# Starting the phase semaphores at one and shifting the waits on them to match, in both attention phases

A Trainium2 kernel in raw Bass, reviewed for correctness before it was run.

## The reference

~~~python
import numpy as np
import jax
import jax.numpy as jnp
def _softmax(x, axis=-1):
    return jax.nn.softmax(x, axis=axis)
def _gelu(x):
    return jax.nn.gelu(x, approximate=True)
def _silu(x):
    return jax.nn.silu(x)
def _sigmoid(x):
    return jax.nn.sigmoid(x)
def _layernorm(x, axis=-1, eps=1e-05):
    m = jnp.mean(x, axis=axis, keepdims=True)
    v = jnp.var(x, axis=axis, keepdims=True)
    return (x - m) / jnp.sqrt(v + eps)
def _scatter_add(tgt, idx, src, axis=0):
    return tgt.at[idx].add(src)
def _segment_sum(src, seg, n):
    return jax.ops.segment_sum(src, seg, n)
kernel_name = 'mk_prb_d1_jaxref_r8_bf357b'
def setup_inputs(seed: int=0):
    np.random.seed(seed)
    _w = jnp.asarray
    def _L0_attn_setup():
        import jax, jax.numpy as jnp
        import numpy as np
        D_MODEL = 128
        N_HEAD = 16
        D_HEAD = D_MODEL // N_HEAD
        N_CTX = 256
        ROPE_BASE = 10000.0
        SCALE = 1
        def _rope_cache(seq_len, d_head, dtype=jnp.float32):
            inv_freq = 1.0 / ROPE_BASE ** (jnp.arange(0, d_head, 2, dtype=jnp.float32) / d_head)
            t = jnp.arange(seq_len, dtype=jnp.float32)
            freqs = jnp.outer(t, inv_freq)
            emb = jnp.concatenate([freqs, freqs], -1)
            cos = jnp.cos(emb)[None, :, None, :].astype(dtype)
            sin = jnp.sin(emb)[None, :, None, :].astype(dtype)
            return (cos, sin)
        def _apply_rope(x, cos, sin):
            x_even = x[..., 0::2]
            x_odd = x[..., 1::2]
            x_rot = jnp.stack([-x_odd, x_even], axis=-1).reshape(x.shape)
            return x * cos + x_rot * sin
        def _rmsnorm(x, w):
            eps = jnp.finfo(x.dtype).eps
            var = jnp.mean(jnp.square(x), axis=-1, keepdims=True)
            return x * jax.lax.rsqrt(var + eps) * w
        key = jax.random.key(seed)
        ks = jax.random.split(key, 9)
        B, S = (2, N_CTX)
        x = jax.random.normal(ks[0], (B, S, D_MODEL), jnp.float32)
        s = 0.02
        Wq = jax.random.normal(ks[1], (D_MODEL, D_MODEL), jnp.float32) * s
        bq = jax.random.normal(ks[2], (D_MODEL,), jnp.float32) * s
        Wk = jax.random.normal(ks[3], (D_MODEL, D_MODEL), jnp.float32) * s
        bk = jax.random.normal(ks[4], (D_MODEL,), jnp.float32) * s
        Wv = jax.random.normal(ks[5], (D_MODEL, D_MODEL), jnp.float32) * s
        bv = jax.random.normal(ks[6], (D_MODEL,), jnp.float32) * s
        Wo = jax.random.normal(ks[7], (D_MODEL, D_MODEL), jnp.float32) * s
        norm_w = jnp.ones((D_HEAD,), jnp.float32)
        return {'x': x, 'Wq': Wq, 'bq': bq, 'Wk': Wk, 'bk': bk, 'Wv': Wv, 'bv': bv, 'Wo': Wo, 'norm_w': norm_w}
    _L0_attn_in = _L0_attn_setup()
    def _L0_ffn_setup():
        import jax, jax.numpy as jnp
        import numpy as np
        D = 128
        H = 4
        HD = D // H
        E = 8
        FF = 512
        CAP_FACTOR = 1.0
        def _ln(x, g, b, eps=1e-05):
            mu = jnp.mean(x, -1, keepdims=True)
            v = jnp.mean((x - mu) ** 2, -1, keepdims=True)
            return (x - mu) * jax.lax.rsqrt(v + eps) * g + b
        def _mha(x, w, b, ow, ob):
            L, N, _ = x.shape
            qkv = x @ w.T + b
            q, k, v = jnp.split(qkv, 3, axis=-1)
            rh = lambda t: t.reshape(L, N, H, HD).transpose(1, 2, 0, 3)
            q, k, v = (rh(q), rh(k), rh(v))
            scores = jnp.einsum('nhld,nhmd->nhlm', q, k) / np.float32(np.sqrt(HD))
            attn = jax.nn.softmax(scores, axis=-1)
            o = jnp.einsum('nhlm,nhmd->nhld', attn, v).transpose(2, 0, 1, 3).reshape(L, N, D)
            return o @ ow.T + ob
        def _moe(x, wg, w1, b1, w2, b2):
            L, N, _ = x.shape
            S = L * N
            cap = int(CAP_FACTOR * S) // E
            xf = x.reshape(S, D)
            gates = jax.nn.softmax(xf @ wg, axis=-1)
            idx = jnp.argmax(gates, axis=-1)
            mask1 = jax.nn.one_hot(idx, E, dtype=x.dtype)
            loc = jnp.sum((jnp.cumsum(mask1, 0) - 1.0) * mask1, -1).astype(jnp.int32)
            keep = loc < cap
            gate_val = jnp.take_along_axis(gates, idx[:, None], -1)[:, 0]
            slot = jnp.where(keep, idx.astype(jnp.int32) * cap + loc, E * cap)
            disp = jnp.zeros((E * cap, D), x.dtype).at[slot].set(xf, mode='drop')
            disp = disp.reshape(E, cap, D)
            h = jnp.einsum('ecd,edf->ecf', disp, w1) + b1[:, None, :]
            y = (jnp.einsum('ecf,efd->ecd', h, w2) + b2[:, None, :]).reshape(E * cap, D)
            out = jnp.where(keep[:, None], gate_val[:, None] * y[jnp.minimum(slot, E * cap - 1)], 0.0)
            return out.reshape(L, N, D)
        key = jax.random.key(seed)
        ks = jax.random.split(key, 8)
        L, N = (128, 16)
        s = 0.02
        return {'x': jax.random.normal(ks[0], (L, N, D), jnp.float32), 'in_proj_w': jax.random.normal(ks[1], (3 * D, D), jnp.float32) * s, 'in_proj_b': jnp.zeros((3 * D,), jnp.float32), 'out_proj_w': jax.random.normal(ks[2], (D, D), jnp.float32) * s, 'out_proj_b': jnp.zeros((D,), jnp.float32), 'ln1_g': jnp.ones((D,), jnp.float32), 'ln1_b': jnp.zeros((D,), jnp.float32), 'ln2_g': jnp.ones((D,), jnp.float32), 'ln2_b': jnp.zeros((D,), jnp.float32), 'wg': jax.random.normal(ks[3], (D, E), jnp.float32) * s, 'w1': jax.random.normal(ks[4], (E, D, FF), jnp.float32) * s, 'b1': jnp.zeros((E, FF), jnp.float32), 'w2': jax.random.normal(ks[5], (E, FF, D), jnp.float32) * s, 'b2': jnp.zeros((E, D), jnp.float32)}
    _L0_ffn_in = _L0_ffn_setup()
    _d = {'L0_attn_x': _L0_attn_in['x'], 'L0_attn_Wq': _L0_attn_in['Wq'], 'L0_attn_bq': _L0_attn_in['bq'], 'L0_attn_Wk': _L0_attn_in['Wk'], 'L0_attn_bk': _L0_attn_in['bk'], 'L0_attn_Wv': _L0_attn_in['Wv'], 'L0_attn_bv': _L0_attn_in['bv'], 'L0_attn_Wo': _L0_attn_in['Wo'], 'L0_attn_norm_w': _L0_attn_in['norm_w'], 'L0_ffn_in_proj_w': _L0_ffn_in['in_proj_w'], 'L0_ffn_in_proj_b': _L0_ffn_in['in_proj_b'], 'L0_ffn_out_proj_w': _L0_ffn_in['out_proj_w'], 'L0_ffn_out_proj_b': _L0_ffn_in['out_proj_b'], 'L0_ffn_ln1_g': _L0_ffn_in['ln1_g'], 'L0_ffn_ln1_b': _L0_ffn_in['ln1_b'], 'L0_ffn_ln2_g': _L0_ffn_in['ln2_g'], 'L0_ffn_ln2_b': _L0_ffn_in['ln2_b'], 'L0_ffn_wg': _L0_ffn_in['wg'], 'L0_ffn_w1': _L0_ffn_in['w1'], 'L0_ffn_b1': _L0_ffn_in['b1'], 'L0_ffn_w2': _L0_ffn_in['w2'], 'L0_ffn_b2': _L0_ffn_in['b2']}
    _x0 = _d['L0_attn_x']
    _d['L0_attn_x'] = jax.random.normal(jax.random.fold_in(jax.random.key(seed), 1), (16, 512, 128), dtype=_x0.dtype)
    del _x0
    return _d
def reference(L0_attn_x, L0_attn_Wq, L0_attn_bq, L0_attn_Wk, L0_attn_bk, L0_attn_Wv, L0_attn_bv, L0_attn_Wo, L0_attn_norm_w, L0_ffn_in_proj_w, L0_ffn_in_proj_b, L0_ffn_out_proj_w, L0_ffn_out_proj_b, L0_ffn_ln1_g, L0_ffn_ln1_b, L0_ffn_ln2_g, L0_ffn_ln2_b, L0_ffn_wg, L0_ffn_w1, L0_ffn_b1, L0_ffn_w2, L0_ffn_b2):
    def _L0_attn_ref(x, Wq, bq, Wk, bk, Wv, bv, Wo, norm_w):
        import jax, jax.numpy as jnp
        import numpy as np
        D_MODEL = 128
        N_HEAD = 16
        D_HEAD = D_MODEL // N_HEAD
        N_CTX = 256
        ROPE_BASE = 10000.0
        SCALE = 1
        def _rope_cache(seq_len, d_head, dtype=jnp.float32):
            inv_freq = 1.0 / ROPE_BASE ** (jnp.arange(0, d_head, 2, dtype=jnp.float32) / d_head)
            t = jnp.arange(seq_len, dtype=jnp.float32)
            freqs = jnp.outer(t, inv_freq)
            emb = jnp.concatenate([freqs, freqs], -1)
            cos = jnp.cos(emb)[None, :, None, :].astype(dtype)
            sin = jnp.sin(emb)[None, :, None, :].astype(dtype)
            return (cos, sin)
        def _apply_rope(x, cos, sin):
            x_even = x[..., 0::2]
            x_odd = x[..., 1::2]
            x_rot = jnp.stack([-x_odd, x_even], axis=-1).reshape(x.shape)
            return x * cos + x_rot * sin
        def _rmsnorm(x, w):
            eps = jnp.finfo(x.dtype).eps
            var = jnp.mean(jnp.square(x), axis=-1, keepdims=True)
            return x * jax.lax.rsqrt(var + eps) * w
        B, S, _ = x.shape
        split = lambda t: t.reshape(B, S, N_HEAD, D_HEAD)
        q = split(x @ Wq.T + bq)
        k = split(x @ Wk.T + bk)
        v = split(x @ Wv.T + bv)
        cos, sin = _rope_cache(S, D_HEAD, x.dtype)
        q = _apply_rope(_rmsnorm(q, norm_w), cos, sin)
        k = _apply_rope(_rmsnorm(k, norm_w), cos, sin)
        scores = jnp.einsum('bqhd,bkhd->bhqk', q, k)
        causal = jnp.tril(jnp.ones((S, S), x.dtype))
        pattern = jnp.square(scores / D_HEAD) * causal
        z = jnp.einsum('bhqk,bkhd->bqhd', pattern, v).reshape(B, S, D_MODEL)
        return x + z @ Wo.T * SCALE
    def _L0_ffn_ref(x, in_proj_w, in_proj_b, out_proj_w, out_proj_b, ln1_g, ln1_b, ln2_g, ln2_b, wg, w1, b1, w2, b2):
        import jax, jax.numpy as jnp
        import numpy as np
        D = 128
        H = 4
        HD = D // H
        E = 8
        FF = 512
        CAP_FACTOR = 1.0
        def _ln(x, g, b, eps=1e-05):
            mu = jnp.mean(x, -1, keepdims=True)
            v = jnp.mean((x - mu) ** 2, -1, keepdims=True)
            return (x - mu) * jax.lax.rsqrt(v + eps) * g + b
        def _mha(x, w, b, ow, ob):
            L, N, _ = x.shape
            qkv = x @ w.T + b
            q, k, v = jnp.split(qkv, 3, axis=-1)
            rh = lambda t: t.reshape(L, N, H, HD).transpose(1, 2, 0, 3)
            q, k, v = (rh(q), rh(k), rh(v))
            scores = jnp.einsum('nhld,nhmd->nhlm', q, k) / np.float32(np.sqrt(HD))
            attn = jax.nn.softmax(scores, axis=-1)
            o = jnp.einsum('nhlm,nhmd->nhld', attn, v).transpose(2, 0, 1, 3).reshape(L, N, D)
            return o @ ow.T + ob
        def _moe(x, wg, w1, b1, w2, b2):
            L, N, _ = x.shape
            S = L * N
            cap = int(CAP_FACTOR * S) // E
            xf = x.reshape(S, D)
            gates = jax.nn.softmax(xf @ wg, axis=-1)
            idx = jnp.argmax(gates, axis=-1)
            mask1 = jax.nn.one_hot(idx, E, dtype=x.dtype)
            loc = jnp.sum((jnp.cumsum(mask1, 0) - 1.0) * mask1, -1).astype(jnp.int32)
            keep = loc < cap
            gate_val = jnp.take_along_axis(gates, idx[:, None], -1)[:, 0]
            slot = jnp.where(keep, idx.astype(jnp.int32) * cap + loc, E * cap)
            disp = jnp.zeros((E * cap, D), x.dtype).at[slot].set(xf, mode='drop')
            disp = disp.reshape(E, cap, D)
            h = jnp.einsum('ecd,edf->ecf', disp, w1) + b1[:, None, :]
            y = (jnp.einsum('ecf,efd->ecd', h, w2) + b2[:, None, :]).reshape(E * cap, D)
            out = jnp.where(keep[:, None], gate_val[:, None] * y[jnp.minimum(slot, E * cap - 1)], 0.0)
            return out.reshape(L, N, D)
        y1 = _ln(x + _mha(x, in_proj_w, in_proj_b, out_proj_w, out_proj_b), ln1_g, ln1_b)
        y2 = _ln(y1 + _moe(y1, wg, w1, b1, w2, b2), ln2_g, ln2_b)
        return y2
    x = L0_attn_x
    xn = _layernorm(x, axis=-1)
    x = x + _L0_attn_ref(xn, L0_attn_Wq, L0_attn_bq, L0_attn_Wk, L0_attn_bk, L0_attn_Wv, L0_attn_bv, L0_attn_Wo, L0_attn_norm_w) + _L0_ffn_ref(xn, L0_ffn_in_proj_w, L0_ffn_in_proj_b, L0_ffn_out_proj_w, L0_ffn_out_proj_b, L0_ffn_ln1_g, L0_ffn_ln1_b, L0_ffn_ln2_g, L0_ffn_ln2_b, L0_ffn_wg, L0_ffn_w1, L0_ffn_b1, L0_ffn_w2, L0_ffn_b2)
    return x
_drawn_inputs = setup_inputs
def setup_inputs(seed=0):
    import zlib
    import numpy as np
    out = dict(_drawn_inputs(seed))
    spreads = {'L0_attn_norm_w': (1.0, 0.2),
     'L0_ffn_in_proj_b': (0.0, 0.8),
     'L0_ffn_out_proj_b': (0.0, 0.1),
     'L0_ffn_ln1_g': (1.0, 0.2),
     'L0_ffn_ln1_b': (0.0, 0.1),
     'L0_ffn_ln2_g': (1.0, 0.2),
     'L0_ffn_ln2_b': (0.0, 0.1),
     'L0_ffn_b1': (0.0, 0.8),
     'L0_ffn_b2': (0.0, 0.8)}
    factors = {'L0_attn_bq': 5.955,
     'L0_attn_bk': 5.098,
     'L0_ffn_in_proj_w': 8.0,
     'L0_ffn_out_proj_w': 6.519,
     'L0_ffn_wg': 7.555,
     'L0_ffn_w1': 8.0,
     'L0_ffn_w2': 8.0}
    for name, (base, spread) in spreads.items():
        noise = np.random.default_rng([zlib.crc32(name.encode()), seed]).standard_normal(out[name].shape)
        drawn = base * np.exp(spread * noise) if base else spread * noise
        out[name] = jnp.asarray(drawn.astype(out[name].dtype))
    for name, factor in factors.items():
        out[name] = (out[name] * factor).astype(out[name].dtype)
    return out
~~~

## The kernel before

This version passed the check below.

Parts that the change does not touch are left out, as marked.

~~~python
from contextlib import ExitStack
import numpy as np
import concourse.bass as bass
from concourse import mybir
ALU = mybir.AluOpType
ACT = mybir.ActivationFunctionType
F32 = mybir.dt.float32
BF16 = mybir.dt.bfloat16
AX = mybir.AxisListType.X
P = 128
D = 128
LB, NS = 16, 512
TT = 4
NB = LB * NS // (TT * P)
HA, DA = 16, 8
HB, DB = 4, 32
GA = 4
OFF = 5
FB = HA * OFF * DA // P
E, FF = 8, 512
CAP = LB * NS // E
LN_EPS = 1e-5
RMS_EPS = float(np.finfo(np.float32).eps)
NEG = -1e30
class Batch:
    def __init__(self, i, off):
        self.i, self.off = i, off
    def next(self):
        return Batch(self.i, self.off + 1)
    def prev(self):
        return Batch(self.i, self.off - 1)
    @property
    def number(self):
        return self.i * 2 + self.off
    @property
    def parity(self):
        return self.off % 2
class Signal:
    def __init__(self, sem, per, before=0):
        self.sem, self.per, self.before = sem, per, before
def after(eng, sig, b, n=None):
    n = sig.per if n is None else n
    const = b.off * sig.per + n + sig.before
    if isinstance(b.i, int):
        value = b.i * 2 * sig.per + const
        if value > 0:
            eng.wait_ge(sig.sem, value)
    else:
        assert const >= 0, "a wait below zero"
        eng.wait_ge(sig.sem, b.i * (2 * sig.per) + const)
def after_alone(eng, sig, b, n, alone):
    after(eng, sig, b, n)
    eng.sem_inc(alone, 1)
def build(nc, t):
    x, out = t["x"], t["out"]
    ctx = ExitStack()
    with ctx:
        def sb(name, shape, dt=F32):
            return ctx.enter_context(nc.sbuf_tensor(name, shape, dt))
        bank = [ctx.enter_context(nc.psum_tensor(f"bank{i}", [P, 512], F32)) for i in range(8)]
        ident = sb("ident", [P, P])
        wqkvT = sb("wqkvT", [P, 3 * D])
        woT = sb("woT", [P, D])
        ipT = sb("ipT", [P, 3 * D])
        opT = sb("opT", [P, D])
        mexp = sb("mexp", [P, E * D])
        cpad = sb("cpad", [TT * E, TT, D])
        wg = sb("wg", [P, E])
        bqkv = sb("bqkv", [P, 3 * D])
        bcol = sb("bcol", [P, 3])
        pbias = sb("pbias", [P, D])
        ln = sb("ln", [P, 4, D])
        nw = sb("nw", [P, DA])
        rope = sb("rope", [P, 2, TT, DA])
        featw = sb("featw", [P, FB, D])
        jmask = sb("jmask", [P, GA])
        blockmask = sb("blockmask", [P, 32])
        upper = sb("upper", [P, P], BF16)
        ones = sb("ones", [P, P], BF16)
        first = sb("first", [P, E])
        mhalf = sb("mhalf", [P, TT])
        lneps = sb("lneps", [P, TT])
        tmask = sb("tmask", [TT * E, TT])
        eps = sb("eps", [P, 1])
        carry = sb("carry", [P, E])
        y1_dram = t["y1"]
        setup(nc, t, bank, locals())
        softmax_attention(nc, t, bank, locals())
        squared_attention_and_experts(nc, t, bank, locals())
def setup(nc, t, bank, m):
    opT, mexp, cpad, rope, nw, tmask = m["opT"], m["mexp"], m["cpad"], m["rope"], m["nw"], m["tmask"]
    FC = FF // P
    ctx = ExitStack()
    with ctx:
        def sb(name, shape, dt=F32):
            return ctx.enter_context(nc.sbuf_tensor(name, shape, dt))
        def sem(name):
            return ctx.enter_context(nc.semaphore(name))
# ... lines 99 to 109 left out
        small_loads = []
        fills, zeroed, rope_ready, bvrep_ready, b1pad_ready, pb_full, pb_ready = (
            sem(n) for n in ("fills", "zeroed", "rope_ready", "bvrep_ready", "b1pad_ready", "pb_full", "pb_ready"))
        m_full, m_read, c_full, c_ready, cpad_ready = (
            sem(n) for n in ("m_full", "m_read", "c_full", "c_ready", "cpad_ready"))
# ... lines 115 to 125 left out
        @block.sync
        def _(sp):
            for e in range(0, E, 4):
                sp.dma_start(w1T[:, e:e + 4], t["w1T"][:, e:e + 4]).then_inc(experts_loaded, 16)
                sp.dma_start(w2[:, e:e + 4], t["w2"][:, e:e + 4]).then_inc(experts_loaded, 16)
        @block.scalar
        def _(act):
# ... lines 133 to 135 left out
        def _(pool):
            nc.gpsimd.memset(b1pad[:], 0.0).then_inc(zeroed, 1)
            nc.gpsimd.memset(m["ones"][:], 1.0).then_inc(fills, 1)
            nc.gpsimd.memset(m["mhalf"][:], -0.5).then_inc(fills, 1)
# ... lines 140 to 143 left out
        def _(dve):
# ... lines 145 to 147 left out
            nc.vector.tensor_scalar(bvrep[:], onesf[:], m["bcol"][:, 2:3], None, ALU.mult).then_inc(bvrep_ready, 1)
            dve.wait_ge(zeroed, 1)
            for e in range(E):
                nc.vector.tensor_copy(b1pad[:, e, :, e::E], b1T[:, e, :].unsqueeze(2).broadcast_to([P, FC, TT])).then_inc(b1pad_ready, 1)
# ... lines 152 to 188 left out
def softmax_attention(nc, t, bank, m):
# ... lines 190 to 193 left out
    with ctx:
        def sb(name, shape, dt=F32):
            return ctx.enter_context(nc.sbuf_tensor(name, shape, dt))
        def sig(name, per=1):
            return Signal(ctx.enter_context(nc.semaphore(name)), per)
# ... lines 199 to 204 left out
        xT = [sb(f"xT{i}", [P, TT * P]) for i in two]
        qT = sb("qT", [P, TT * P])
        kTm = sb("kTm", [P, HB, TT * P])
        v = [sb(f"v{i}", [P, TT, D]) for i in two]
        sc = sb("sc", [P, TT * HB, 32])
        mx = sb("mx", [P, TT * HB])
        ex = sb("ex", [P, TT * HB, 32])
        sm = sb("sm", [P, TT * HB])
        rs = sb("rs", [P, TT * HB])
        pr = sb("pr", [P, TT * HB, 32])
        pT = sb("pT", [P, TT * HB, P])
        oT = sb("oT", [P, TT * P])
        y = sb("y", [P, TT, D])
        stats1 = sb("stats1", [P, TT, 6])
        mv1 = sb("mv1", [P, TT, 2])
        rstd1 = sb("rstd1", [P, TT])
        yn = sb("yn", [P, TT, D])
        yg = sb("yg", [P, TT, D])
        y1 = [sb(f"y1_{i}", [P, TT, D]) for i in two]
        x_loaded = [Signal(ctx.enter_context(nc.semaphore(f"a_x_loaded{i}")), 0) for i in two]
        stored = [Signal(ctx.enter_context(nc.semaphore(f"a_y1_stored{i}")), 0) for i in two]
        zeroed = sig("a_zeroed")
        alone = ctx.enter_context(nc.semaphore("a_alone"))
        s = {n: sig("a_" + n, per) for n, per in dict(
            stats=TT, mv=TT, veps=1, rstd=1, xn=TT, xT_full=1, xT=1, q_full=1, q=1, k_full=1, k=HB, v_full=1, v=1,
            sc_full=1, sc=1, mx=1, sub=1, ex=1, sm=1, rs=1, pr=1, pT=TT, o_full=1, o=1, y_full=1, y=1,
            stats1=TT, mv1=TT, veps1=1, rstd1=1, yn=TT, yg=1, y1=1).items()}
        xv = x.rearrange("l (g t n) d -> g n l t d", t=TT, n=8)
        yv = y1_dram.rearrange("l (g t n) d -> g n l t d", t=TT, n=8)
        B_XT, B_Q, B_K, B_V, B_S, B_O, B_Y = bank[0:7]
        block = ctx.enter_context(nc.Block())
        @block.sync
        def _(sp):
            def load(b, wait=True):
                if wait:
                    after(sp, s["xn"], b.prev().prev())
                for n in range(8):
                    sp.dma_start(xs[b.parity][16 * n:16 * n + 16, :, :], xv[b.number, n]).then_inc(x_loaded[b.parity].sem, 16)
            def store(b):
                after(sp, s["y1"], b)
                for n in range(8):
                    sp.dma_start(yv[b.number, n], y1[b.parity][16 * n:16 * n + 16, :, :]).then_inc(stored[b.parity].sem, 16)
            for o in two:
                load(Batch(0, o), wait=False)
            with sp.Fori(0, NB // 2 - 1) as i:
                for o in two:
                    load(Batch(i, o + 2))
                    store(Batch(i, o))
            for o in two:
                store(Batch(NB // 2 - 1, o))
            for o in two:
                sp.wait_ge(stored[o].sem, 128 * (NB // 2))
        @block.tensor
        def _(pe):
            def project(b):
                after(pe, s["xn"], b)
                after(pe, s["xT"], b.prev())
                for c in range(TT):
                    last = nc.tensor.transpose(B_XT[:, c * P:(c + 1) * P], xn[:, c, :], ident[:])
                last.then_inc(s["xT_full"].sem, 1)
                after(pe, s["xT"], b)
                after(pe, s["q"], b.prev())
                nc.tensor.matmul(B_Q[:], ipT[:, 0:D], xT[b.parity][:], start=True, stop=True).then_inc(s["q_full"].sem, 1)
                after(pe, s["k"], b.prev())
                nc.tensor.matmul(B_K[:], ipT[:, D:2 * D], xT[b.parity][:], start=True, stop=True).then_inc(s["k_full"].sem, 1)
                after(pe, s["v"], b.prev())
                for c in range(TT):
                    last = nc.tensor.matmul(B_V[:, c * D:(c + 1) * D], xT[b.parity][:, c * P:(c + 1) * P],
                                            ipT[:, 2 * D:3 * D], start=True, stop=True)
                last.then_inc(s["v_full"].sem, 1)
            def scores(b):
                after(pe, s["q"], b)
                after(pe, s["k"], b)
                after(pe, s["sc"], b.prev())
                for c in range(TT):
                    for k in range(4):
                        a = c * P + 32 * k
                        last = nc.tensor.matmul(B_S[32 * k:32 * k + 32, c * P:(c + 1) * P], qT[:, a:a + 32],
                                                kTm[:, :, a:a + 32], start=True, stop=True)
                last.then_inc(s["sc_full"].sem, 1)
            def values(b):
                after(pe, s["v"], b)
                after(pe, s["pT"], b)
                after(pe, s["o"], b.prev())
                for c in range(TT):
                    for h in range(HB):
                        last = nc.tensor.matmul(B_O[32 * h:32 * h + 32, c * P:(c + 1) * P], v[b.parity][:, c, 32 * h:32 * h + 32],
                                                pT[:, c * HB + h, :], start=True, stop=True)
                last.then_inc(s["o_full"].sem, 1)
            def output(b):
                after(pe, s["o"], b)
                after(pe, s["y"], b.prev())
                for c in range(TT):
                    nc.tensor.matmul(B_Y[:, c * D:(c + 1) * D], oT[:, c * P:(c + 1) * P], opT[:], start=True, stop=False)
                    last = nc.tensor.matmul(B_Y[:, c * D:(c + 1) * D], xT[b.parity][:, c * P:(c + 1) * P], ident[:],
                                            start=False, stop=True)
                last.then_inc(s["y_full"].sem, 1)
            def body(b):
                scores(b)
                project(b.next())
                values(b)
                output(b)
            project(Batch(0, 0))
            with pe.Fori(0, NB // 2 - 1) as i:
                for o in two:
                    body(Batch(i, o))
            body(Batch(NB // 2 - 1, 0))
            last_b = Batch(NB // 2 - 1, 1)
            scores(last_b)
            values(last_b)
            output(last_b)
        @block.scalar
        def _(act):
            def project(b):
# ... lines 319 to 324 left out
                after(act, s["k_full"], b)
                after(act, zeroed, Batch(0, 0), 1)
                for h in range(HB):
                    r = slice(32 * h, 32 * h + 32)
# ... lines 329 to 332 left out
            def exps(b):
                after(act, s["sub"], b)
                after(act, s["pr"], b.prev())
                nc.scalar.activation(ex[:].rearrange("p a k -> p (a k)"), sc[:].rearrange("p a k -> p (a k)"), ACT.Exp).then_inc(s["ex"].sem, 1)
            def outs(b):
                after(act, s["o_full"], b)
                after(act, s["y_full"], b.prev())
                nc.scalar.activation(oT[:], B_O[:], ACT.Copy).then_inc(s["o"].sem, 1)
            project(Batch(0, 0))
            with act.Fori(0, NB // 2 - 1) as i:
                for o in two:
                    b = Batch(i, o)
                    exps(b)
                    project(b.next())
                    outs(b)
            b = Batch(NB // 2 - 1, 0)
            exps(b)
            project(b.next())
            outs(b)
            exps(b.next())
            outs(b.next())
        @block.gpsimd
        def _(pool):
# ... lines 356 to 375 left out
            nc.gpsimd.memset(kTm[:], 0.0)
            nc.gpsimd.memset(pT[:], 0.0).then_inc(zeroed.sem, 1)
            norm_rstd(Batch(0, 0))
            with pool.Fori(0, NB // 2 - 1) as i:
                for o in two:
                    b = Batch(i, o)
# ... lines 382 to 384 left out
                    gain(b)
            b = Batch(NB // 2 - 1, 0)
            norm_rstd(b.next())
            for b in (b, b.next()):
# ... lines 389 to 392 left out
        def _(dve):
            def norm_stats(b):
                dve.wait_ge(x_loaded[b.parity].sem, b.i * 128 + 128 * (b.off // 2 + 1))
                after(dve, s["rstd"], b.prev())
                for c in range(TT):
# ... lines 398 to 408 left out
            def softmax_top(b):
                after(dve, s["sc_full"], b)
                after(dve, s["ex"], b.prev())
                nc.vector.scalar_tensor_tensor(out=sc[:], in0=B_S[:].rearrange("p (a k) -> p a k", k=32), scalar=float(DB) ** -0.5,
                                               in1=blockmask[:].unsqueeze(1).broadcast_to([P, TT * HB, 32]),
                                               op0=ALU.mult, op1=ALU.add).then_inc(s["sc"].sem, 1)
                after(dve, s["sc"], b)
                nc.vector.tensor_reduce(mx[:], sc[:], AX, ALU.max).then_inc(s["mx"].sem, 1)
                after(dve, s["mx"], b)
                nc.vector.tensor_tensor(sc[:], sc[:], mx[:].unsqueeze(2).broadcast_to([P, TT * HB, 32]), ALU.subtract).then_inc(s["sub"].sem, 1)
            def softmax_sum(b):
                after(dve, s["ex"], b)
                nc.vector.tensor_reduce(sm[:], ex[:], AX, ALU.add).then_inc(s["sm"].sem, 1)
                after(dve, s["sm"], b)
                after(dve, s["pr"], b.prev())
                nc.vector.reciprocal(rs[:], sm[:]).then_inc(s["rs"].sem, 1)
            def turn(b):
                after(dve, s["pr"], b)
                after(dve, s["o_full"], b.prev())
                for k in range(4):
                    r = slice(32 * k, 32 * k + 32)
                    nc.vector.transpose(pT[r, :, r], pr[r, :, :]).then_inc(s["pT"].sem, 1)
            def residual(b):
                after(dve, s["y_full"], b)
                after(dve, s["yn"], b.prev())
                nc.vector.tensor_tensor(y[:], B_Y[:].rearrange("p (t d) -> p t d", t=TT),
                                        pbias[:].unsqueeze(1).broadcast_to([P, TT, D]), ALU.add).then_inc(s["y"].sem, 1)
                after(dve, s["y"], b)
                after(dve, s["rstd1"], b.prev())
                for c in range(TT):
                    nc.vector.bn_stats(stats1[:, c, :], y[:, c, :]).then_inc(s["stats1"].sem, 1)
                after_alone(dve, s["stats1"], b, None, alone)
                for c in range(TT):
                    nc.vector.bn_aggr(mv1[:, c, :], stats1[:, c, :]).then_inc(s["mv1"].sem, 1)
            def norm1(b):
                after(dve, s["rstd1"], b)
                after(dve, s["yg"], b.prev())
                for c in range(TT):
                    nc.vector.tensor_scalar(yn[:, c, :], y[:, c, :], mv1[:, c, 0:1], rstd1[:, c:c + 1],
                                            ALU.subtract, ALU.mult).then_inc(s["yn"].sem, 1)
            def shift(b):
                after(dve, s["yg"], b)
                done = b.i * 128 + 128 * (b.off // 2)
                if not isinstance(b.i, int) or done > 0:
                    dve.wait_ge(stored[b.parity].sem, done)
                nc.vector.tensor_tensor(y1[b.parity][:], yg[:], ln[:, 1, :].unsqueeze(1).broadcast_to([P, TT, D]), ALU.add).then_inc(s["y1"].sem, 1)
            after(dve, zeroed, Batch(0, 0), 1)
            norm_stats(Batch(0, 0))
            norm(Batch(0, 0))
            def body(b, more=True):
                if more:
                    norm_stats(b.next())
                softmax_top(b)
                if more:
                    norm(b.next())
                softmax_sum(b)
                turn(b)
                residual(b)
                norm1(b)
                shift(b)
            with dve.Fori(0, NB // 2 - 1) as i:
                for o in two:
                    body(Batch(i, o))
            body(Batch(NB // 2 - 1, 0))
            body(Batch(NB // 2 - 1, 1), more=False)
def squared_attention_and_experts(nc, t, bank, m):
    ident, wqkvT, woT, mexp, cpad, wg, bqkv, ln, rope, featw, jmask = (
        m[k] for k in ("ident", "wqkvT", "woT", "mexp", "cpad", "wg", "bqkv", "ln", "rope", "featw", "jmask"))
    upper, ones, first, mhalf, lneps, eps, carry = (m[k] for k in ("upper", "ones", "first", "mhalf", "lneps", "eps", "carry"))
    x, y1_dram, out = t["x"], t["y1"], t["out"]
    H2 = 2 * HA
    W = OFF * DA
    ctx = ExitStack()
    with ctx:
        def sb(name, shape, dt=F32):
            return ctx.enter_context(nc.sbuf_tensor(name, shape, dt))
        def sem(name):
            return ctx.enter_context(nc.semaphore(name))
        two = range(2)
        xs = [sb(f"b_xs{i}", [P, TT, D]) for i in two]
        y1 = [sb(f"b_y1_{i}", [P, TT, D]) for i in two]
        stats, mv, rstd = sb("b_stats", [P, TT, 6]), sb("b_mv", [P, TT, 2]), sb("b_rstd", [P, TT])
        xn = sb("b_xn", [P, TT, D])
        res = [sb(f"res{i}", [P, TT, D]) for i in two]
        xT = sb("b_xT", [P, TT * P])
        qkv = [sb(f"qkv{i}", [P, TT, 3 * D]) for i in two]
        vm = [sb(f"vm{i}", [P, TT, HA, 32]) for i in two]
        sq = sb("sq", [P, TT, H2, DA])
        ms, lnv, r0, va, ra, rb, rc, rr = (sb(n, [P, TT, H2]) for n in ("ms", "lnv", "r0", "va", "ra", "rb", "rc", "rr"))
        qn = sb("qn", [P, TT, H2, DA])
        t1 = sb("t1", [P, TT, H2, DA])
        t2 = sb("t2", [P, TT, H2, DA])
        qr = sb("qr", [P, TT, 2 * D])
        qd = [sb(f"qd{i}", [P, TT, H2, DA + OFF - 1]) for i in two]
        qm = [sb(f"qm{i}", [P, GA, TT * P]) for i in two]
        kg = [sb(f"kg{i}", [P, GA, TT * P]) for i in two]
        fk = [sb(f"fk{i}", [P, HA, OFF, DA]) for i in two]
        fq = [sb(f"fq{i}", [P, HA, OFF, DA]) for i in two]
        fqT = [sb(f"fqT{i}", [P, FB, P]) for i in two]
        state = [sb(f"state{i}", [P, FB, D]) for i in two]
        pat = [sb(f"pat{i}", [P, HA, P]) for i in two]
        zT = sb("zT", [P, P])
        y1T = sb("y1T", [P, TT * P])
        lg = sb("lg", [P, TT, E])
        top = sb("top", [P, TT])
        sh = sb("sh", [P, TT, E])
        ge = sb("ge", [P, TT, E])
        gs = sb("gs", [P, TT])
        gr = sb("gr", [P, TT])
        pick = sb("pick", [P, TT, E])
        best = sb("best", [P, TT])
        oh = sb("oh", [P, TT, E])
        ohb = sb("ohb", [P, TT, E], BF16)
        loc = sb("loc", [P, TT, E])
        keep = sb("keep", [P, TT, E])
        w = sb("w", [P, TT, E])
        wT = sb("wT", [TT * E, P])
        acc = [sb(f"acc{i}", [P, TT, D]) for i in two]
        stats2, mv2, rstd2 = sb("stats2", [P, TT, 6]), sb("mv2", [P, TT, 2]), sb("rstd2", [P, TT])
        z = sb("z", [P, TT, D])
        zg = sb("zg", [P, TT, D])
        zr = sb("zr", [P, TT, D])
        outs = [sb(f"outs{i}", [P, TT, D]) for i in two]
        S_BANKS, G_BANKS, ST_A, ST_B, B_Z, B_OUT = bank[0:2], bank[2:4], bank[4], bank[5], bank[6], bank[7]
        x_loaded = [sem(f"b_x_loaded{i}") for i in two]
        y_loaded = [sem(f"b_y_loaded{i}") for i in two]
        stored = [sem(f"b_stored{i}") for i in two]
        passed = sem("passed")
        zeroed = Signal(sem("b_zeroed"), 1)
        alone = sem("b_alone")
        s = {n: Signal(sem("b_" + n), per) for n, per in dict(
            stats=TT, mv=TT, veps=1, rstd=1, xn=TT, xxn=1, res=1, xT=1, qkv=TT, qkv_used=1, vm=TT, sq=1, ms=1, lnv=1, r0=1,
            va=1, ra=1, rb=1, rc=1, rr=1, qn=1, t1=TT, t2=2, qr=1, qd=2, qm=GA, kg=GA, q_used=1,
            fk=TT - 1, fq=TT - 1, fqT=2 * (TT - 1), st_full=TT - 1, state=2 * (TT - 1),
            s_full=HA, pat=HA, masked=HA, z_full=TT, z=TT, o_full=TT, y1T=1, lg=1, top=1, sh=1, ge=1, gs=1, gr=1,
            pick=1, best=1, oh=1, ohb=1, loc=1, keep=1, w=1, carry=1, wT=1, acc=TT * E, ym=1,
            stats2=TT, mv2=TT, veps2=1, rstd2=1, z2=TT, zg=1, zr=1, outs=1).items()}
        NEXT = ["xT'", "qkv'0", "qkv'1", "qkv'2", "qkv'3", "q'", "k'"]
        TURNS = ["fq1a", "fq1b", "xT'", "fq2a", "fq2b", "qkv'0", "qkv'1", "qkv'2", "qkv'3", "fq3a", "fq3b",
                 "y1T", "lg", "rank", "wT", "q'", "k'"] + [f"y{c}{h}" for c in range(TT) for h in "ab"] + ["bias"]
        LAST = [n for n in TURNS if n not in NEXT]
        MOVED = {"xT'": ("xT", 1, 1), "q'": ("qm", GA, 1), "k'": ("kg", GA, 1), "y1T": ("y1T", 1, 0), "lg": ("lg", 1, 0),
                 "rank": ("carry", 1, 0), "wT": ("wT", 1, 0), "bias": ("ym", 1, 0)}
        MOVED.update({f"qkv'{c}": ("qkv", c + 1, 1) for c in range(TT)})
        MOVED.update({f"fq{c}{h}": ("fqT", 2 * c - 1 + (h == "b"), 0) for c in range(1, TT) for h in "ab"})
        MOVED.update({f"y{c}{h}": ("acc", E * c + E // 2 * (1 + (h == "b")), 0) for c in range(TT) for h in "ab"})
        assert len(TURNS) % 2 == 0
        class Turn:
            def __init__(self, b, names, name):
                k = names.index(name)
                self.bank = G_BANKS[k % 2]
                if names is NEXT:
                    self.number, self.b0 = k + 1, None
                else:
                    self.number, self.b0 = len(NEXT) + k + 1, b
                self.earlier = (names[k - 2], b) if k >= 2 else (TURNS[k - 2], b.prev())
                if names is NEXT:
                    self.earlier = (names[k - 2], b.prev()) if k >= 2 else None
        def fill(turn):
            if turn.earlier:
                name, b = turn.earlier
                signal, n, ahead = MOVED[name]
                after(nc.tensor, s[signal], b.next() if ahead else b, n)
            return turn.bank
        def result(eng, turn):
            if turn.b0 is None:
                eng.wait_ge(passed, turn.number)
            else:
                eng.wait_ge(passed, turn.b0.i * (2 * len(TURNS)) + turn.b0.off * len(TURNS) + turn.number)
            return turn.bank
        xv = x.rearrange("b (c p) d -> b p c d", p=P)
        yv = y1_dram.rearrange("b (c p) d -> b p c d", p=P)
        ov = out.rearrange("b (c p) d -> b p c d", p=P)
        LASTB = NB // 2 - 1
        block = ctx.enter_context(nc.Block())
        @block.sync
        def _(sp):
            def load(b, wait=True):
                if wait:
                    after(sp, s["res"], b.prev().prev())
                sp.dma_start(xs[b.parity][:], xv[b.number]).then_inc(x_loaded[b.parity], 16)
                if wait:
                    after(sp, s["ym"], b.prev().prev())
                sp.dma_start(y1[b.parity][:], yv[b.number]).then_inc(y_loaded[b.parity], 16)
            def store(b):
                after(sp, s["outs"], b)
                sp.dma_start(ov[b.number], outs[b.parity][:]).then_inc(stored[b.parity], 16)
            for o in two:
                load(Batch(0, o), wait=False)
            with sp.Fori(0, LASTB) as i:
                for o in two:
                    load(Batch(i, o + 2))
                    store(Batch(i, o))
            for o in two:
                store(Batch(LASTB, o))
            for o in two:
                sp.wait_ge(stored[o], 16 * (NB // 2))
        @block.tensor
        def _(pe):
            def pe_xT(b, turn):
                after(pe, s["xn"], b)
                to = fill(turn)
                for c in range(TT):
                    last = nc.tensor.transpose(to[:, c * P:(c + 1) * P], xn[:, c, :], ident[:])
                last.then_inc(passed, 1)
            def pe_qkv(b, c, turn):
                after(pe, s["xT"], b)
                to = fill(turn)
                nc.tensor.matmul(to[:, 0:3 * D], xT[:, c * P:(c + 1) * P], wqkvT[:], start=True, stop=True).then_inc(passed, 1)
            def pe_turn_qk(b, which, turn):
                after(pe, s["qr"], b)
                to = fill(turn)
                for c in range(TT):
                    last = nc.tensor.transpose(to[:, c * P:(c + 1) * P], qr[:, c, which * D:(which + 1) * D], ident[:])
                last.then_inc(passed, 1)
            def pe_scores(b, c):
                after(pe, s["qm"], b)
                after(pe, s["kg"], b)
                for g in range(GA):
                    n = c * GA + g
                    if n >= 2:
                        after(pe, s["pat"], b, n - 1)
                    else:
                        after(pe, s["pat"], b.prev())
                    last = nc.tensor.matmul(S_BANKS[n % 2][:].rearrange("p (j q) -> p j q", j=GA), kg[b.parity][:, g, c * P:(c + 1) * P],
                                            qm[b.parity][:, :, c * P:(c + 1) * P], start=True, stop=True)
                    last.then_inc(s["s_full"].sem, 1)
            def pe_fq(b, c, turns):
                after(pe, s["fq"], b, c)
                for k in range(FB):
                    turn = turns[k // 4]
                    if k % 4 == 0:
                        to = fill(turn)
                    last = nc.tensor.transpose(to[:, k % 4 * P:(k % 4 + 1) * P], fq[(c + 1) % 2][:].rearrange("p h o i -> p (h o i)")[:, k * P:(k + 1) * P], ident[:])
                    if k in (3, FB - 1):
                        last.then_inc(passed, 1)
            def pe_state(b, c):
                after(pe, s["fk"], b, c + 1)
                if c == 0:
                    after(pe, s["state"], b.prev())
                else:
# ... lines 650 to 674 left out
            def pe_out(b, c):
                after(pe, s["z"], b, c + 1)
                if c == 0:
                    after(pe, s["outs"], b.prev())
                nc.tensor.matmul(B_OUT[:, c * D:(c + 1) * D], zT[:], woT[:], start=True, stop=True).then_inc(s["o_full"].sem, 1)
            def pe_y1T(b, turn):
                pe.wait_ge(y_loaded[b.parity], b.i * 16 + 16 * (b.off // 2 + 1))
                to = fill(turn)
                for c in range(TT):
# ... lines 684 to 759 left out
            T = lambda name: Turn(b0, NEXT, name)
# ... lines 761 to 771 left out
        def _(act):
# ... lines 773 to 870 left out
            act.preload_act_table_set("natural_log_exp_and_others")
            after(act, zeroed, Batch(0, 0), 1)
            b0 = Batch(0, 0)
            act_xT(b0, Turn(b0, NEXT, "xT'"))
# ... lines 875 to 885 left out
        def _(pool):
# ... lines 887 to 940 left out
            for i in two:
                nc.gpsimd.memset(vm[i][:], 0.0)
                last = nc.gpsimd.memset(kg[i][:], 0.0)
            last.then_inc(zeroed.sem, 1)
            after(pool, zeroed, Batch(0, 0), 1)
            zero = pool.to_reg(0.0)
            b0 = Batch(0, 0)
# ... lines 948 to 956 left out
        def _(dve):
            def dve_stats(b):
                dve.wait_ge(x_loaded[b.parity], b.i * 16 + 16 * (b.off // 2 + 1))
                after(dve, s["veps"], b.prev())
                for c in range(TT):
# ... lines 962 to 1060 left out
            def dve_rank(b, turn):
                src = result(dve, turn)
                nc.vector.tensor_tensor(loc[:], src[:, 0:TT * E].rearrange("p (c e) -> p c e", c=TT),
                                        carry[:].unsqueeze(1).broadcast_to([P, TT, E]), ALU.add).then_inc(s["loc"].sem, 1)
                after(dve, s["loc"], b)
                nc.vector.tensor_tensor(carry[:], src[:, TT * E:(TT + 1) * E], carry[:], ALU.add).then_inc(s["carry"].sem, 1)
                nc.vector.scalar_tensor_tensor(out=keep[:], in0=loc[:], scalar=float(CAP), in1=oh[:], op0=ALU.is_lt, op1=ALU.mult).then_inc(s["keep"].sem, 1)
                after(dve, s["keep"], b)
                after(dve, s["gr"], b)
                after(dve, s["acc"], b.prev())
                nc.vector.tensor_tensor(w[:], keep[:], gr[:].unsqueeze(2).broadcast_to([P, TT, E]), ALU.mult).then_inc(s["w"].sem, 1)
            def dve_expert(b, c, half, turn):
                src = result(dve, turn)
                after(dve, s["w"], b)
                for k in range(E // 2):
                    e = half * (E // 2) + k
                    if e:
                        after(dve, s["acc"], b, c * E + e)
                    else:
                        after(dve, s["z2"], b.prev())
                    prior = y1[b.parity][:, c, :] if e == 0 else acc[(e + 1) % 2][:, c, :]
                    nc.vector.scalar_tensor_tensor(out=acc[e % 2][:, c, :], in0=src[:, k * D:(k + 1) * D], scalar=w[:, c, e:e + 1], in1=prior,
                                                   op0=ALU.mult, op1=ALU.add).then_inc(s["acc"].sem, 1)
            def dve_ln2(b, turn):
                src = result(dve, turn)
                after(dve, s["acc"], b)
                nc.vector.tensor_tensor(acc[0][:], acc[1][:], src[:].rearrange("p (c d) -> p c d", c=TT), ALU.add).then_inc(s["ym"].sem, 1)
                after(dve, s["ym"], b)
                for c in range(TT):
                    nc.vector.bn_stats(stats2[:, c, :], acc[0][:, c, :]).then_inc(s["stats2"].sem, 1)
                after_alone(dve, s["stats2"], b, None, alone)
                for c in range(TT):
                    nc.vector.bn_aggr(mv2[:, c, :], stats2[:, c, :]).then_inc(s["mv2"].sem, 1)
            def dve_out(b):
                after(dve, s["rstd2"], b)
                after(dve, s["zg"], b.prev())
                for c in range(TT):
                    nc.vector.tensor_scalar(z[:, c, :], acc[0][:, c, :], mv2[:, c, 0:1], rstd2[:, c:c + 1], ALU.subtract, ALU.mult).then_inc(s["z2"].sem, 1)
                after(dve, s["zg"], b)
                nc.vector.tensor_tensor(zr[:], zg[:], res[b.parity][:], ALU.add).then_inc(s["zr"].sem, 1)
                after(dve, s["zr"], b)
                after(dve, s["o_full"], b)
                done = b.i * 16 + 16 * (b.off // 2)
                if not isinstance(b.i, int) or done > 0:
                    dve.wait_ge(stored[b.parity], done)
                nc.vector.tensor_tensor(outs[b.parity][:], zr[:], B_OUT[:].rearrange("p (c d) -> p c d", c=TT), ALU.add).then_inc(s["outs"].sem, 1)
            def body(b, names):
                def T(name):
                    return Turn(b, names, name)
                n, more = b.next(), names is TURNS
                dve_fk(b, 0)
                dve_fq(b, 1)
                dve_fk(b, 1)
                dve_fq(b, 2)
                if more:
                    dve_stats(n)
                dve_state(b, 0)
                if more:
                    dve_xn(n)
                    dve_res(n)
                dve_state(b, 1)
                dve_fk(b, 2)
                dve_fq(b, 3)
                if more:
                    dve_qkv(n, 0, T("qkv'0"))
                    dve_qkv(n, 1, T("qkv'1"))
                    dve_qkv(n, 2, T("qkv'2"))
                    dve_qkv(n, 3, T("qkv'3"))
                dve_state(b, 2)
                if more:
                    dve_ms(n)
                dve_gate(b, T("lg"))
                if more:
                    dve_qn(n)
                dve_rank(b, T("rank"))
                if more:
                    dve_rope(n)
                    dve_qm(n, T("q'"))
                for c in range(TT):
                    dve_expert(b, c, 0, T(f"y{c}a"))
                    dve_expert(b, c, 1, T(f"y{c}b"))
                dve_ln2(b, T("bias"))
                dve_out(b)
            after(dve, zeroed, Batch(0, 0), 1)
            b0 = Batch(0, 0)
            dve_stats(b0)
            dve_xn(b0)
            dve_res(b0)
            for c in range(TT):
# ... lines 1150 to 1181 left out
_INS = ["attn_x", "attn_Wq", "attn_bq", "attn_Wk", "attn_bk", "attn_Wv", "attn_bv", "attn_Wo", "attn_norm_w",
# ... lines 1183 to 1199 left out
SCRATCH = (("y1", (LB, NS, D)),)
def kernel(**inputs):
# ... lines 1202 to 1205 left out
    t = {n.removesuffix("_dram"): nc.dram_tensor(n, a.shape, mybir.dt.from_np(a.dtype), kind="ExternalInput").ap() for n, a in arrays.items()}
    t["out"] = nc.dram_tensor("out_dram", (LB, NS, D), F32, kind="ExternalOutput").ap()
    for n, shape in SCRATCH:
        t[n] = nc.dram_tensor(n + "_scratch", shape, F32, kind="Internal").ap()
# ... lines 1210 to 1213 left out
~~~

## The change

Every wait of the two pipelined phases should be for a positive count, including the first trip of a hardware loop, where "the previous batch is done" used to be a wait for zero. The sync engine adds one to every `Signal` in `s`, to `zeroed` and to both `stored` semaphores, once, before its loop. `after` and the hand-written `stored` waits then ask for one more than before. The unused `before` field of `Signal` goes away, and the second phase's `stored` semaphores become `Signal`s so that the same helper can bump them.

~~~diff
--- before.py
+++ after.py
@@ -35,20 +35,23 @@
     @property
     def parity(self):
         return self.off % 2
 class Signal:
-    def __init__(self, sem, per, before=0):
-        self.sem, self.per, self.before = sem, per, before
+    def __init__(self, sem, per):
+        self.sem, self.per = sem, per
+def start(eng, signals):
+    for sig in signals:
+        eng.sem_inc(sig.sem, 1)
 def after(eng, sig, b, n=None):
     n = sig.per if n is None else n
-    const = b.off * sig.per + n + sig.before
+    const = b.off * sig.per + n
     if isinstance(b.i, int):
         value = b.i * 2 * sig.per + const
         if value > 0:
-            eng.wait_ge(sig.sem, value)
+            eng.wait_ge(sig.sem, value + 1)
     else:
         assert const >= 0, "a wait below zero"
-        eng.wait_ge(sig.sem, b.i * (2 * sig.per) + const)
+        eng.wait_ge(sig.sem, b.i * (2 * sig.per) + const + 1)
 def after_alone(eng, sig, b, n, alone):
     after(eng, sig, b, n)
     eng.sem_inc(alone, 1)
 def build(nc, t):
@@ -245,16 +248,17 @@
                 for n in range(8):
                     sp.dma_start(yv[b.number, n], y1[b.parity][16 * n:16 * n + 16, :, :]).then_inc(stored[b.parity].sem, 16)
             for o in two:
                 load(Batch(0, o), wait=False)
+            start(sp, [*s.values(), zeroed, *stored])
             with sp.Fori(0, NB // 2 - 1) as i:
                 for o in two:
                     load(Batch(i, o + 2))
                     store(Batch(i, o))
             for o in two:
                 store(Batch(NB // 2 - 1, o))
             for o in two:
-                sp.wait_ge(stored[o].sem, 128 * (NB // 2))
+                sp.wait_ge(stored[o].sem, 128 * (NB // 2) + 1)
         @block.tensor
         def _(pe):
             def project(b):
                 after(pe, s["xn"], b)
@@ -449,9 +453,9 @@
             def shift(b):
                 after(dve, s["yg"], b)
                 done = b.i * 128 + 128 * (b.off // 2)
                 if not isinstance(b.i, int) or done > 0:
-                    dve.wait_ge(stored[b.parity].sem, done)
+                    dve.wait_ge(stored[b.parity].sem, done + 1)
                 nc.vector.tensor_tensor(y1[b.parity][:], yg[:], ln[:, 1, :].unsqueeze(1).broadcast_to([P, TT, D]), ALU.add).then_inc(s["y1"].sem, 1)
             after(dve, zeroed, Batch(0, 0), 1)
             norm_stats(Batch(0, 0))
             norm(Batch(0, 0))
@@ -531,9 +535,9 @@
         outs = [sb(f"outs{i}", [P, TT, D]) for i in two]
         S_BANKS, G_BANKS, ST_A, ST_B, B_Z, B_OUT = bank[0:2], bank[2:4], bank[4], bank[5], bank[6], bank[7]
         x_loaded = [sem(f"b_x_loaded{i}") for i in two]
         y_loaded = [sem(f"b_y_loaded{i}") for i in two]
-        stored = [sem(f"b_stored{i}") for i in two]
+        stored = [Signal(sem(f"b_stored{i}"), 0) for i in two]
         passed = sem("passed")
         zeroed = Signal(sem("b_zeroed"), 1)
         alone = sem("b_alone")
         s = {n: Signal(sem("b_" + n), per) for n, per in dict(
@@ -591,19 +595,20 @@
                     after(sp, s["ym"], b.prev().prev())
                 sp.dma_start(y1[b.parity][:], yv[b.number]).then_inc(y_loaded[b.parity], 16)
             def store(b):
                 after(sp, s["outs"], b)
-                sp.dma_start(ov[b.number], outs[b.parity][:]).then_inc(stored[b.parity], 16)
+                sp.dma_start(ov[b.number], outs[b.parity][:]).then_inc(stored[b.parity].sem, 16)
             for o in two:
                 load(Batch(0, o), wait=False)
+            start(sp, [*s.values(), zeroed, *stored])
             with sp.Fori(0, LASTB) as i:
                 for o in two:
                     load(Batch(i, o + 2))
                     store(Batch(i, o))
             for o in two:
                 store(Batch(LASTB, o))
             for o in two:
-                sp.wait_ge(stored[o], 16 * (NB // 2))
+                sp.wait_ge(stored[o].sem, 16 * (NB // 2) + 1)
         @block.tensor
         def _(pe):
             def pe_xT(b, turn):
                 after(pe, s["xn"], b)
@@ -1101,9 +1106,9 @@
                 after(dve, s["zr"], b)
                 after(dve, s["o_full"], b)
                 done = b.i * 16 + 16 * (b.off // 2)
                 if not isinstance(b.i, int) or done > 0:
-                    dve.wait_ge(stored[b.parity], done)
+                    dve.wait_ge(stored[b.parity].sem, done + 1)
                 nc.vector.tensor_tensor(outs[b.parity][:], zr[:], B_OUT[:].rearrange("p (c d) -> p c d", c=TT), ALU.add).then_inc(s["outs"].sem, 1)
             def body(b, names):
                 def T(name):
                     return Turn(b, names, name)
~~~

## The check

The check is the build for the chip, then a run in the instruction-level simulator with its race detector on. The run must end, and the outputs must be finite and agree with the reference within bounds. The ways it can end:

A. it passes
B. a data race: two accesses to the same memory (SBUF, PSUM or DRAM) that nothing orders, a PSUM bank conflict among them
C. a semaphore race: a wait that different increments can meet, or an increment or clear that is not ordered with a wait and can change what the wait sees
D. deadlock or hang: instructions wait on each other for ever, whether the build finds the cycle, the simulator stops, or the run times out
E. NaN or inf turns up in an output or on the way
F. wrong values: finite, but they differ from the reference by more than the check allows
G. a read of memory that was never written or still holds another tile's data, or an access out of bounds
H. the build refuses the kernel: no space, an operand or instruction that the hardware rules do not allow, or a check of the builder such as low-precision accumulation
I. the chip stops the program with an error

## The review, before the run

The change touches no buffer, shape or arithmetic. What can break is the pairing of the extra increment with the extra one in each wait, and the order between the sync engine's increment and the other engines' increments of the same semaphore.

**Coverage.** `start(sp, [*s.values(), zeroed, *stored])` runs in both phases, before `sp.Fori`, so exactly once. All waits through `after` gain one, and the signals they name are in `s` or are `zeroed`. `fill` also goes through `after`. The hand-written `stored` waits became `done + 1`, `128 * (NB // 2) + 1` and `16 * (NB // 2) + 1`. `x_loaded`, `y_loaded` and `passed` are not bumped, and their raw `wait_ge` calls are unchanged. `alone` is never waited on in the code shown. `setup` uses plain semaphores in the code shown.

**Counts.** NB = 16, so `Fori(0, 7)` covers batches 0 to 13, and two more follow.
- In phase one, a `stored` semaphore takes 8 batches × 8 DMAs × 16 = 1024, plus 1. The last wait is 1025.
- In `shift`, trip i waits for 128·i + 1. At that point only i stores of that parity can have been issued, because the next store waits on `y1` from this very `shift`. The sum is exact.
- In phase two, the total is 8 × 16 + 1 = 129, which matches.
- `acc` peaks at 32 × 16 + 1 = 513.

**First trip.** `after(pe, s["sc"], b.prev())` at i = 0 was a wait for 0 and is now a wait for 1. The sync engine's increment meets it. The same holds for `fill` with `("y3b", b.prev())`: (0 − 1)·32 + 32 = 0, so the wait is for 1. The integer path still skips `value <= 0`, and its assertion still tests `const` without the added one.

**Could an engine's own increment stand in for the bump?** This is the dangerous case. `fq` can be raised twice before TensorE reads it, so a wait for 2 could be met by two VectorE increments if the bump came late.

It cannot come late. The sync engine bumps all of `s` first and `zeroed` after that. VectorE opens both phases with `after(dve, zeroed, Batch(0, 0), 1)`, now a wait for 2. Only two increments of `zeroed` exist, GpSimd's memset and the sync engine's, so both are needed.

Every VectorE increment is therefore ordered after every bump in `s`. TensorE first waits on `xn`. In phase two, ScalarE and GpSimd wait on `zeroed` themselves. In phase one their first steps should hang off `xT_full` and `mv`, though those lines are not shown. Each bump thus acts as an initial value.

**`zeroed`.** GpSimd and the sync engine increment it without mutual order, but the wait is for the full sum. No subset of increments meets it and nobody waits for 1.

**`stored`.** Its bump comes after `zeroed`, so it is ordered by the sync engine's own program before any store DMA. VectorE's wait for 1 depends on that bump alone, since the first store needs VectorE's result.

**Deadlock.** The sync engine reaches `start` after `load(..., wait=False)`, which waits for nothing. No cycle passes through the bump.

**Semaphore reuse between phases.** The sync engine already incremented `b_x_loaded` by DMA at the head of its block in the passing version. Early increments there are not new.

**Build.** `sem_inc` is already used on VectorE through `after_alone`, and `done + 1` extends an expression that was already a sum. No visible code passes `before`. The keyword `start=True` of `matmul` does not clash with the new function.

**Least trusted place.** `stored` is now both a DMA semaphore and one raised by 1. The Trainium skill's page "DMA: Bandwidth & Descriptors" advises a dedicated semaphore that is 0 at first DMA use and waits in multiples of 16; 129 and 1025 break that advice. The arithmetic stays exact, so only a builder or detector rule would object. The second doubt is the pair of unordered increments on `zeroed`, should the detector demand a single producer.

Chances: A 74%, B 2%, C 11%, D 4%, E 1%, F 1%, G 1%, H 5%, I 1%.

Forecast: A

## The result

The version passed the check.

## Which parts matter

Each of these was run through the same check:

- the change without its part at lines 47 to 249 (from `eng.wait_ge(sig.sem, value)`) of the kernel before: deadlocked ("DeadlockException: Deadlock detected! / simulate(): machine quiescent with 6 timeline(s) still parked — deadlock: /   core 0 I-1035: parked on SemWait { wait: SyncWait { sync_type: semaphore, id: 116, ant_name: Some("a_y1_stored0"), wait_mode: sem_ge_reg, wait_value: None, wait_reg: Some("DVE_tmp_1032") }, receive_overhead_ns: 7 }")

## Why

The check passed, and in the code shown the added increments and the raised waits agree in number and order. Four places carried the risk.

**The bump of `stored`.** In code order, VectorE's `dve.wait_ge(stored[b.parity].sem, done + 1)` stands in `shift`, ahead of the `tensor_tensor` that raises `s["y1"]`. The sync engine's `store(b)` begins with `after(sp, s["y1"], b)` and only then issues the DMAs that raise `stored`.

At trip 0, offset 0, `done` is 0 and the wait is for 1. No store can come first, so only `start(sp, [*s.values(), zeroed, *stored])` can supply that 1.

The run with a part left out confirms this. By its line range it drops both `+ 1` terms in `after` and the first phase's `start` call, and keeps `done + 1`. It deadlocked with a wait parked on "a_y1_stored0" through the register "DVE_tmp_1032". VectorE waits for the first store of parity 0, and the sync engine waits for the `y1` that VectorE raises only after that wait. By the count above this is the first trip of the loop.

**Numbers on `stored`.** NB is 16, so each parity stores 8 batches.
- The first phase adds 8 × 8 × 16 = 1024 and the bump, against `128 * (NB // 2) + 1` = 1025.
- The second phase adds 8 × 16 = 128 and the bump, against 129.
- Inside the loops the wait equals the sum of everything that can have been issued so far plus the bump, because the next store of that parity needs the result behind this very wait.

**Order between the bump and other increments.** A bump must not be replaceable by an increment from the engine being tracked. In the second phase `after(pe, s["fq"], b, c)` asks for 2 at c = 1 of batch 0. Two VectorE increments of `fq` could meet that if the bump were late.

The list order prevents it, since all of `s` is bumped before `zeroed`. VectorE starts with `after(dve, zeroed, Batch(0, 0), 1)`, now a wait for 2. In the lines shown only GpSimd's memset and the sync engine raise `zeroed`, once each, so passing that wait proves that every bump in `s` has happened. Listing `zeroed` first would remove this proof (not run).

The two increments of `zeroed` have no order between them. The race detector was on and accepted them, which fits a wait for their full sum.

**The skipped branch.** `if value > 0` still tests the value without the added one. Statically known waits for nothing stay skipped, while register waits that came to zero on the first trip now ask for 1 and are met by the bump.

The evidence leaves some things open. The partial run removed the first phase's bump and the raised waits of `after` together. Keeping the bump while leaving `after` unraised would let those waits pass one increment early (not run). Raising `after` without any bump would leave waits one short (not run). The second phase's `start` was never removed by itself (not run). The kernel before also passed, so no run shows that waits for zero did harm in the simulator.

## On a chip

The Trainium skill's page "DMA: Bandwidth & Descriptors" says that a DMA semaphore should be dedicated, must be 0 at first DMA use and should be waited on in multiples of 16. The `stored` semaphores of both phases now stand at 1 before their first DMA, and the last waits on them are for 129 or 1025. The counts are exact in the code and passed in the simulator, but nothing shown tells how a chip run treats that start value.

## The review in hindsight

The forecast was right. The deciding step was the search for an increment that could stand in for the bump: "The sync engine bumps all of `s` first and `zeroed` after that." Together with the wait for 2 on `zeroed`, this orders VectorE's increments after every bump in `s`, as the code shows.

The review also wrote that "VectorE's wait for 1 depends on that bump alone, since the first store needs VectorE's result". The partial run bears this out, since without the bump the simulator stopped on "a_y1_stored0".

Its two stated doubts did not materialise. Neither the builder nor the race detector objected to `stored` starting at 1, nor to two unordered increments of `zeroed`. The claim that ScalarE and GpSimd in the first phase hang off `xT_full` and `mv` was marked as resting on lines not shown. One slip is small: the assertion that the review ascribes to the integer path stands in the register path.

## What to carry to other kernels

When semaphores are given a starting count by an increment in the program, check that each raised wait has its bump and that each wait on a bumped semaphore is raised, hand-written waits included. A raised wait without its bump deadlocks when the only other increment comes from behind that wait, as the partial run showed. Then check that no other increment can take the bump's place: find the gate that proves the bumps are done before the tracked engine starts, and check that the gate's own wait needs the sum of all its increments. Check also whether DMAs raise the semaphore, since the page named above wants such a semaphore at 0 at first DMA use.
